# A change to a kernel

A Trainium2 kernel in raw Bass. Each change is traced through the code before it is run; then its result is given, and at the end why.

## The inputs

From the reference program:

~~~python
kernel_name = 'mk_prb_d2_jaxref_r8_28e499'
~~~

The reference program's inputs, by name, type and shape:

~~~text
L0_attn_x: float32 [32, 256, 128]
L0_attn_rms_w: float32 [128]
L0_attn_in_proj: float32 [128, 512]
L0_attn_conv_w: float32 [256, 4]
L0_attn_conv_b: float32 [256]
L0_attn_x_proj: float32 [256, 40]
L0_attn_dt_w: float32 [8, 256]
L0_attn_dt_b: float32 [256]
L0_attn_A_log: float32 [256, 16]
L0_attn_D: float32 [256]
L0_attn_out_proj: float32 [256, 128]
L0_ffn_Wr: float32 [128, 8]
L0_ffn_br: float32 [8]
L0_ffn_W1: float32 [8, 128, 512]
L0_ffn_b1: float32 [8, 512]
L0_ffn_W2: float32 [8, 512, 128]
L0_ffn_b2: float32 [8, 128]
L1_attn_Wq_down: float32 [128, 1024]
L1_attn_Wk_down: float32 [128, 1024]
L1_attn_Wv_down: float32 [128, 1024]
L1_attn_Wq_up_c: float32 [64, 4]
L1_attn_Wq_up_e: float32 [64, 4]
L1_attn_Wk_up_c: float32 [64, 4]
L1_attn_Wk_up_e: float32 [64, 4]
L1_attn_Wv_up: float32 [64, 8]
L1_attn_Wc: float32 [128, 128]
L1_ffn_wg: float32 [128, 128]
L1_ffn_we: float32 [128, 128, 128]
~~~

## The kernel

This version passes the check below. Parts that the changes do not touch are left out, as marked.

~~~python
from contextlib import ExitStack
import numpy as np
import concourse.bass as bass
from concourse import mybir
F32 = mybir.dt.float32
BF16 = mybir.dt.bfloat16
ALU = mybir.AluOpType
ACT = mybir.ActivationFunctionType
AX = mybir.AxisListType
P = 128
NTOK = 32 * 256
NT = NTOK // P
D = 128
L = 256
EPS = 1e-5
T0 = 512
J0 = T0 // P
IT0 = NTOK // T0
HALF = 2
S = 16
NQ = 4
CB = P // NQ
DB = P // CB
TILES = HALF * NQ * DB
SLOTS = TILES // 2
RANK = 8
E0 = 8
FB = 4
# ... lines 29 to 32 left out
        self.sem, self.per = sem, per
    def at(self, c, k):
        return c * self.per + (2 * self.per + k)
def layer0(nc, ctx, t, dram, scratch):
    def sb(name, shape, dt=F32):
        return ctx.enter_context(nc.sbuf_tensor(name, shape, dt))
    def signal(name, per):
        return Signal(ctx.enter_context(nc.semaphore(name)), per)
    def sem(name):
        return ctx.enter_context(nc.semaphore(name))
# ... lines 43 to 45 left out
    ident, wvg = t["ident"], t["wvg"]
    inproj = sb("inproj", [P, 4 * P]); rmsw = sb("rmsw", [P, 1])
# ... lines 48 to 50 left out
    Wr = sb("Wr", [P, E0]); br = sb("br", [P, E0]); W1 = sb("W1", [P, E0, FB * P]); b1 = sb("b1", [P, E0, FB])
    W2 = sb("W2", [P, E0, FB, D]); b2 = sb("b2", [J0 * E0, J0, D])
# ... lines 53 to 55 left out
    XI = sb("XI", [P, J0, D]); XN = sb("XN", [P, J0, D]); XQ = sb("XQ", [P, J0, D]); XO = sb("XO", [P, J0, D])
    xrT = sb("xrT", [P, T0]); dtB = sb("dtB", [P, T0])
    xch = sb("xch", [P, HALF, T0]); th = sb("th", [P, HALF, T0]); tz = sb("tz", [P, HALF, T0]); soft = sb("soft", [P, HALF, T0])
    umax, lnw, one_w, tanhz = xch, th, tz, xch
    delta, dx = soft, tz
    lg = sb("lg", [P, J0, E0]); pe_ = sb("pe_", [P, J0, E0]); pr = sb("pr", [P, J0, E0]); g4 = sb("g4", [P, 3, J0])
    gt = sb("gt", [P, J0, E0, E0]); eq = sb("eq", [P, J0, E0, E0]); cnt = sb("cnt", [P, J0, E0]); cum = sb("cum", [P, J0, E0])
    xnT = sb("xnT", [P, 2, T0]); xi = sb("xi", [P, 2, HALF, T0]); z0 = sb("z0", [P, T0]); z1 = sb("z1", [P, 2, T0])
    y = sb("y", [P, HALF, T0]); FF = sb("FF", [P, 2, J0, D])
    gate = sb("gate", [P, 2, J0, E0]); gT = sb("gT", [J0 * E0, 2, P])
    REP = sb("REP", [P, 2, HALF, DB, T0])
    DR, DX = REP[:, 0], REP[:, 1]
    BC = sb("BC", [P, 2, 4, T0]); dBx = sb("dBx", [P, 2, 2, T0]); PR = sb("PR", [P, 2 * DB, T0])
    hT = sb("hT", [P, 2, FB, T0])
    dA = ctx.enter_context(nc.psum_tensor("dA", [P, 3, T0], F32))
    YS = ctx.enter_context(nc.psum_tensor("YS", [P, T0], F32))
    UP = [ctx.enter_context(nc.psum_tensor(f"UP{i}", [P, 512], F32)) for i in range(2)]
# ... lines 73 to 86 stand in the diff
    bc_loaded = [signal(f"bc_loaded{i}", 16 * NQ) for i in range(2)]
    dr_loaded = [signal(f"dr_loaded{i}", 16 * NQ) for i in range(HALF)]; dx_loaded = [signal(f"dx_loaded{i}", 16 * NQ) for i in range(HALF)]
    xo_stored = signal("xo_stored", 16)
    wloaded = sem("wloaded"); dloaded = sem("dloaded"); wT = sem("wT"); wTc = sem("wTc"); wE = sem("wE"); stat_step2 = sem("stat_step2")
    root_done2 = sem("root_done2"); loaded = sem("loaded"); xloaded = [sem(f"xloaded{i}") for i in range(XC + 1)]; zeroed = sem("zeroed"); stat_step = sem("stat_step")
    root_done = sem("root_done"); prep = sem("prep"); aexp = sem("aexp"); paced = sem("paced0"); sp_paced = sem("sp_paced")
    block = ctx.enter_context(nc.Block())
    loads = [
        (rmsw[:], dram["L0_attn_rms_w"].rearrange("(p a) -> p a", a=1)),
        (inproj[:], dram["L0_attn_in_proj"]),
# ... lines 97 to 116 left out
    wloads = [
# ... lines 118 to 123 left out
    WD, WDT = flat[:, 0:3 * HEADS * LAT].rearrange("p (n c) -> p n c", n=3), flat[:, 3 * HEADS * LAT:4 * HEADS * LAT]
    BD = PR[:].rearrange("p a b -> p (a b)")[:, 0:3 * 4 * DH].rearrange("p (n r h d) -> p n r h d", n=3, r=2, h=2)
    dloads = [(WD[:, n, :], dram[f"L1_attn_W{k}_down"]) for n, k in enumerate("qkv")]
    for hh in range(2):
        rows = slice(LAT * hh, LAT * hh + LAT)
        for n, k in enumerate("qk"):
            c_, e_ = dram[f"L1_attn_W{k}_up_c"], dram[f"L1_attn_W{k}_up_e"]
            dloads += [(BD[rows, n, 0, hh, 0:4], c_), (BD[rows, n, 0, hh, 4:8], e_)]
            pair = e_.rearrange("l (i two) -> l i two", two=2)
            dst = BD[rows, n, 1, hh, 4:8].rearrange("p (i two) -> p i two", two=2)
            dloads += [(dst[:, :, 0:1], pair[:, :, 1:2]), (dst[:, :, 1:2], pair[:, :, 0:1])]
        dloads += [(BD[rows, 2, 0, hh, :], dram["L1_attn_Wv_up"])]
# ... lines 136 to 159 stand in the diff
    @block.sync
    def _(sp):
        xd = tokens(dram["L0_attn_x"].rearrange("b t d -> (b t) d"))
        sp.dma_start(X0[:, 0:J0, :], xd[:, 0:J0, :]).then_inc(xloaded[0], 16)
        sp.wait_ge(zeroed, 1)
        for dst, src in loads:
            sp.dma_start(dst, src, allow_slow_non_contiguous=True).then_inc(loaded, 16)
        for g in range(XC):
            tiles = slice(J0 + g * XT, J0 + (g + 1) * XT)
# ... lines 169 to 175 left out
        def load_bc(g, src):
            for r in range(NQ):
                row = 8 * r + 4 * g
                sp.dma_start(BC[CB * r:CB * r + CB, g, :, :], src[row:row + 4, :].unsqueeze(0).to_broadcast([CB, 4, T0])).then_inc(bc_loaded[g].sem, 16)
# ... lines 180 to 183 left out
        def load_dx(h, n, q):
            sp.wait_ge(dbx_ready.sem, dbx_ready.at(n - 1, 8 * h + 8))
            sp.wait_ge(e_stored.sem, e_stored.at(n, 16))
# ... lines 187 to 192 stand in the diff
        def save(it):
# ... lines 194 to 232 stand in the diff
    @block.tensor
    def _(pe):
        for s in (front, upf, downf, sumf, outf):
            pe.sem_inc(s.sem, 2 * s.per)
        pe.wait_ge(loaded, LOADED)
        pe.wait_ge(prep, 1)
        def project(n, part):
            if part == 0:
                pe.wait_ge(dloaded, 16 * len(dloads))
                if n:
                    pe.wait_ge(wTc, 2 * n)
                for b in range(8):
                    last = nc.tensor.transpose(dA[:, 0:2, :].rearrange("p h t -> p (h t)")[:, b * P:(b + 1) * P], WD[:, n, b * P:(b + 1) * P], ident[:])
                last.then_inc(wT, 1)
            else:
                pe.wait_ge(wTc, 2 * n + 1)
                for b in range(8):
# ... lines 250 to 267 stand in the diff
            last.then_inc(downf.sem, 1)
        def add_states(b, it):
            q = b % NQ
            pe.wait_ge(prod_done.sem, prod_done.at(it, DB * b + DB))
            if q == 0:
                pe.wait_ge(ev_done.sem, ev_done.at(it, b // NQ))
            for j in range(DB):
# ... lines 275 to 286 stand in the diff
                for h in range(HALF):
                    last = nc.tensor.matmul(FRO[:, j * P:(j + 1) * P], y[:, h, j * P:(j + 1) * P], outproj[:, h, :],
                                            start=False, stop=(h == 1))
# ... lines 290 to 355 stand in the diff
        def between(s):
            if PROJ0 <= s < PROJ0 + 6:
# ... lines 358 to 365 stand in the diff
            act.sem_inc(s.sem, 2 * s.per)
        def roots(tiles, stat_step, root_done):
# ... lines 368 to 373 left out
        nc.scalar.activation(A[:], A[:], ACT.Exp).then_inc(aexp, 1)
# ... lines 375 to 387 left out
        def between(s):
# ... lines 389 to 393 left out
        def make_da(k, it):
            if k >= TILES:
                k, it = k - TILES, it + 1
            h, q, j = place(k)
            if k % (NQ * DB) == 0:
                act.wait_ge(dr_loaded[h].sem, dr_loaded[h].at(it, 16 * NQ))
            act.wait_ge(prod_done.sem, prod_done.at(it, LAST_IN_BANK.get(k, k - 2)))
            nc.scalar.activation(dA[:, k % 3, :], DR[:, h, j, :], ACT.Exp, scale=A[:, h, j, q:q + 1]).then_inc(da_ready.sem, 1)
        def relu(e, it, f):
# ... lines 403 to 409 stand in the diff
                relu(E0, -1, f)
# ... lines 411 to 486 stand in the diff
            pool.sem_inc(s.sem, 2 * s.per)
        nc.gpsimd.memset(PR[:, 0, 0:3 * 4 * DH], 0.0)
        nc.gpsimd.memset(b2[:], 0.0).then_inc(zeroed, 1)
        pool.wait_ge(stat_step, 21)
        pool.wait_ge(prep, 1)
        def make_dbx(s, it):
            if s >= SLOTS:
                s, it = s - SLOTS, it + 1
            h, q, j = place(2 * s)
            if s % (SLOTS // 2) == 0:
                pool.wait_ge(dx_loaded[h].sem, dx_loaded[h].at(it, 16 * NQ))
            if h == 0 and q % 2 == 0 and j == 0:
                pool.wait_ge(bc_loaded[q // 2].sem, bc_loaded[q // 2].at(it, 16 * NQ))
            pool.wait_ge(scan_done.sem, scan_done.at(it, 2 * s - 2))
            nc.gpsimd.tensor_tensor(dBx[:, s % 2], DX[:, h, j:j + 2, :], BC[:, q // 2, q % 2, :].unsqueeze(1).to_broadcast([P, 2, T0]),
                                    ALU.mult).then_inc(dbx_ready.sem, 1)
        def times_z(h, it, par):
# ... lines 504 to 534 stand in the diff
            elif s == 6:
# ... lines 536 to 542 stand in the diff
                nc.gpsimd.tensor_tensor(eq[:], eq[:], tri, ALU.mult).then_inc(rank_step.sem, 1)
                pool.wait_ge(rank_step.sem, rank_step.at(n, 1))
# ... lines 545 to 556 stand in the diff
        for s in (conv_step, gate_step, z_done, xi_done, log_step, delta_done, scan_done, prod_done, ev_done, x_done, restat, acc_done):
            dve.sem_inc(s.sem, 2 * s.per)
# ... lines 559 to 575 left out
        def between(s):
# ... lines 577 to 595 left out
        def scan(k, it):
            dve.wait_ge(da_ready.sem, da_ready.at(it, k + 1))
            if k % 2 == 0:
                dve.wait_ge(dbx_ready.sem, dbx_ready.at(it, k // 2 + 1))
            for b in range(T0 // L):
                h = dA[:, k % 3, b * L:(b + 1) * L]
                last = nc.vector.tensor_tensor_scan(h, h, dBx[:, k // 2 % 2, k % 2, b * L:(b + 1) * L], 0.0, ALU.mult, ALU.add)
            last.then_inc(scan_done.sem, 1)
        def times_c(k, it):
            q = place(k)[1]
            dve.wait_ge(scan_done.sem, scan_done.at(it, k + 1))
            if k % DB == 0:
                dve.wait_ge(sumf.sem, sumf.at(it, k // DB - 1))
                dve.wait_ge(bc_loaded[q // 2].sem, bc_loaded[q // 2].at(it, 16 * NQ))
            nc.vector.tensor_tensor(PR[:, k % (2 * DB), :], dA[:, k % 3, :], BC[:, q // 2, 2 + q % 2, :], ALU.mult).then_inc(prod_done.sem, 1)
        def evacuate(h, it, par):
# ... lines 612 to 630 stand in the diff
        def restatistic(it):
            dve.wait_ge(x_done.sem, x_done.at(it, 1))
# ... lines 633 to 662 stand in the diff
        def seqs(ap):
            return ap.rearrange("p (b l) -> p b l", l=L)
        def over(v, n=E0):
            return v.unsqueeze(2).to_broadcast([P, J0, n])
        def fore(s, n, q):
            def gstep(ins, k):
                ins.then_inc(gate_step.sem, 1)
# ... lines 670 to 677 stand in the diff
                    if k > 1:
# ... lines 679 to 694 stand in the diff
                dve.wait_ge(rank_step.sem, rank_step.at(n - 1, 3))
# ... lines 696 to 720 stand in the diff
                nc.vector.scalar_tensor_tensor(z1[:, q, :], tanhz[:, 1, :], 1.0, FRO[:], ALU.add, ALU.mult).then_inc(z_done.sem, 1)
        pipeline(fore, lambda: None, slot, end, dve, between)
        dve.wait_ge(restat.sem, restat.at(IT0 - 1, 1))
J1 = L // P
NSEQ = NTOK // L
HEADS, LAT, DH = 16, 64, 8
# ... lines 727 to 761 left out
def layer1(nc, ctx, t, dram, scratch):
    def sb(name, shape, dt=F32):
        return ctx.enter_context(nc.sbuf_tensor(name, shape, dt))
    def signal(name, per):
        return Signal(ctx.enter_context(nc.semaphore(name)), per)
    def sem(name):
        return ctx.enter_context(nc.semaphore(name))
    X, ident, identb, WE, carry = t["X"], t["ident"], t["identb"], t["WE"], t["carry"]
# ... lines 770 to 777 left out
    XN = sb("XN2", [P, 2, J1, D]); XM = sb("XM2", [P, J1, D]); xnT = sb("xnT2", [P, L])
# ... lines 779 to 802 left out
    xn_ready = signal("xn_ready1", 2); rest = signal("rest1", 3); v_placed = signal("v_placed", 1)
# ... lines 804 to 816 left out
    def schedule(eng, norm=None, front=None, split=None, pass1=None, maxima=None, pass2=None, values=None, epilogue=None):
# ... lines 818 to 820 left out
        def step(c, par, normed=True, fronted=True, passed1=True, passed2=True, closed=True):
# ... lines 822 to 872 left out
    def _(sp):
        x1 = scratch["x1"].rearrange("(i p) d -> p i d", p=P)
        sp.dma_start(X[:, 0:FEW, :], x1[:, 0:FEW, :]).then_inc(x_loaded[0], 16)
        for dst, src in loads:
# ... lines 877 to 893 left out
        def load(half, c, par):
            sp.wait_ge(p2.sem, p2.at(c - 2, 2 * half + 2))
            heads = slice(half * HEADS // 2, (half + 1) * HEADS // 2)
            src = parts_d[par].rearrange("(h d) (r q t) -> d r q h t", d=DH, r=3, q=2)
# ... lines 898 to 906 left out
        def front(k, c, par):
# ... lines 908 to 919 left out
        schedule(sp, norm=norm, front=front, split=split, pass1=pass1, maxima=maxima)
# ... lines 921 to 925 left out
    def _(pe):
# ... lines 927 to 931 left out
        def front(k, c, par):
# ... lines 933 to 1047 left out
        schedule(pe, front=front, pass1=pass1, maxima=maxima, pass2=pass2, values=values, epilogue=epilogue)
    @block.scalar
    def _(act):
# ... lines 1051 to 1055 left out
        def front(k, c, par):
# ... lines 1057 to 1089 left out
        schedule(act, front=front, split=split, maxima=maxima, pass2=pass2, values=values, epilogue=epilogue)
# ... lines 1091 to 1128 left out
    def _(dve):
# ... lines 1130 to 1141 left out
        def front(k, c, par):
# ... lines 1143 to 1225 left out
        schedule(dve, front=front, pass1=pass1, epilogue=epilogue)
        dve.wait_ge(offs, NT)
def experts1(nc, ctx, t, dram, scratch, out):
    def sb(name, shape, dt=F32):
        return ctx.enter_context(nc.sbuf_tensor(name, shape, dt))
    def sem(name):
        return ctx.enter_context(nc.semaphore(name))
    X, ident, WE, carry, iota = t["X"], t["ident"], t["WE"], t["carry"], t["iota"]
# ... lines 1234 to 1416 left out
def build(nc, dram, out):
    def scr(name, shape, dt):
        return nc.dram_tensor(name, shape, dt, kind="Internal").ap()
# ... lines 1420 to 1432 left out
        t = {"ident": sb("ident", [P, P]), "identb": sb("identb", [P, P], BF16),
             "stats": sb("stats", [P, NT, 6]), "wvg": sb("wvg", [P, 2 * P])}
# ... lines 1435 to 1438 left out
        t.update(X=sb("X", [P, NT, D]), WE=sb("WE", [P, E1, D]), carry=sb("carry", [P, 2, P]), EF=sb("EF", [P, NT, 2]), EU=sb("EU", [P, NT, 2], U32),
                 LG=sb("LG", [P, NT, 2]), LOC=sb("LOC", [P, NT, 2]), off=sb("off", [P, NT]), iota=sb("iota", [P, P]))
# ... lines 1441 to 1448 left out
def kernel(**inputs):
# ... lines 1450 to 1454 left out
    arrays, dram = {}, {}
    for name, a in given.items():
        arrays[f"in_{name}"] = a
        dram[name] = nc.dram_tensor(f"in_{name}", a.shape, mybir.dt.from_np(a.dtype), kind="ExternalInput").ap()
# ... lines 1459 to 1462 left out
~~~

## The check

Each version is built for the chip and then run in the instruction-level simulator with its race detector on. The run must end, and the outputs must be finite and agree with the reference within bounds. A version can fail by a data race, a semaphore race, a deadlock, NaN or inf, wrong values, a read of memory that it has not written, or a refusal by the build. The simulator fills memory that was never written with NaN and refuses most reads of bytes that still belong to an earlier tile. The race detector takes semaphore waits and drains, with what follows from them, as order. Queue order serves between TensorE's matmuls and transposes, except in the row-tile case below; on another engine it does not order a compute instruction's write after an earlier compute instruction's read, whatever the distance. It also counts as data races, when nothing orders them, two engines on one PSUM bank and 32-partition quadrant, reads included; two matmuls from different row tiles of one tiling mode into one bank and quadrant; and two Pool instructions in which different Q7 cores both read or both write the same 16 partitions, the cores being counted from each operand's start partition. A wait on an engine's compute instruction covers its earlier compute instructions. Most reads of SBUF or PSUM bytes last written under another tensor's name are refused, padding included.

## Change 1, to the kernel above

~~~diff
--- before.py
+++ after.py
@@ -73,14 +73,14 @@
     DN = ctx.enter_context(nc.psum_tensor("DN", [P, 512], F32))
     FRO = ctx.enter_context(nc.psum_tensor("FRO", [P, 512], F32))
     front = signal("front", 11)
-    upf = signal("upf", E0 * FB); downf = signal("downf", E0); sumf = signal("sumf", HALF * NQ); outf = signal("outf", 1)
+    upf = signal("upf", E0 * FB); downf = signal("downf", 2 * E0); sumf = signal("sumf", HALF * NQ); outf = signal("outf", 1)
     xT_copied = signal("xT_copied", 2); tap_done = signal("tap_done", 2); tanh_x = signal("tanh_x", 1); tanh_z = signal("tanh_z", 2)
     gexp = signal("gexp", 1); gT_copied = signal("gT_copied", 1); dt_copied = signal("dt_copied", 1); u_done = signal("u_done", 2)
     sp_done = signal("sp_done", 3); relu_done = signal("relu_done", E0 * FB); da_ready = signal("da_ready", TILES)
     conv_step = signal("conv_step", 6); gate_step = signal("gate_step", 12); z_done = signal("z_done", 2); xi_done = signal("xi_done", 1)
     log_step = signal("log_step", 2); delta_done = signal("delta_done", 1)
     scan_done = signal("scan_done", TILES); prod_done = signal("prod_done", TILES)
-    ev_done = signal("ev_done", HALF); x_done = signal("x_done", 1); restat = signal("restat", 1); acc_done = signal("acc_done", E0)
+    ev_done = signal("ev_done", HALF); x_done = signal("x_done", 1); restat = signal("restat", 1); acc_done = signal("acc_done", 2 * E0)
     xn_ready = signal("xn_ready", 4); dbx_ready = signal("dbx_ready", SLOTS); yz_done = signal("yz_done", HALF)
     dx_done = signal("dx_done", 1); rank_step = signal("rank_step", 3); r_done = signal("r_done", 1)
     xi_loaded = signal("xi_loaded", 16); b_stored = signal("b_stored", 16); d_stored = signal("d_stored", 16); e_stored = signal("e_stored", 16)
@@ -136,24 +136,33 @@
     FIRST, OTHERS = slice(0, J0), slice(J0, NT)
     STATS_END = 2 * XC
     PROJ0 = 8
+    EARLY = 4
     def place(k):
         return k // (NQ * DB), k // DB % NQ, k % DB
-    def pipeline(fore, start, slot, end, eng, between=lambda s: None):
-        def nothing(s, n, q):
-            pass
+    def pipeline(fore, start, slot, end, eng, between=lambda s: None, rest=lambda s, it, **kind: None):
+        def iteration(it, par, **kind):
+            for s in range(SLOTS):
+                slot(s, it, par, **kind)
+                if not kind.get("final"):
+                    fore(s, it + 1, 1 - par)
+                    if s >= SLOTS - EARLY and not kind.get("last_front"):
+                        fore(s - SLOTS, it + 2, par)
+                rest(s, it, **kind)
+        for s in range(SLOTS - EARLY, SLOTS):
+            fore(s - SLOTS, 0, 0)
         for s in range(SLOTS):
             fore(s, 0, 0)
             between(s)
+            if s >= SLOTS - EARLY:
+                fore(s - SLOTS, 1, 1)
         start()
-        for s in range(SLOTS):
-            slot(s, 0, 0, fore, first=True)
-        with eng.Fori(0, IT0 // 2 - 1) as i:
+        iteration(0, 0, first=True)
+        with eng.Fori(0, IT0 // 2 - 2) as i:
             for k in range(2):
-                it, par = i * 2 + (1 + k), 1 - k
-                for s in range(SLOTS):
-                    slot(s, it, par, fore)
-        for s in range(SLOTS):
-            slot(s, IT0 - 1, 1, nothing, final=True)
+                iteration(i * 2 + (1 + k), 1 - k)
+        iteration(IT0 - 3, 1)
+        iteration(IT0 - 2, 0, last_front=True)
+        iteration(IT0 - 1, 1, final=True)
         end(IT0 - 1, 1)
     def tokens(ap):
         return ap.rearrange("(i p) d -> p i d", p=P)
@@ -187,6 +196,7 @@
             load_rep(DX, e_d[q], h, dx_loaded)
         def load_states(g, n, q):
             sp.wait_ge(dbx_ready.sem, dbx_ready.at(n - 1, 12 + 4 * g))
+            sp.sem_inc(sp_paced, 1)
             sp.wait_ge(prod_done.sem, prod_done.at(n - 1, 24 + 8 * g))
             sp.wait_ge(b_stored.sem, b_stored.at(n, 16))
             load_bc(g, b_d[q])
@@ -194,39 +204,46 @@
             sp.wait_ge(x_done.sem, x_done.at(it, 1))
             sp.sem_inc(sp_paced, 1)
             sp.dma_start(tokens(x1_d)[:, bass.ds(it * J0, J0), :], XO[:]).then_inc(xo_stored.sem, 16)
-        def slot(s, it, par, fore, first=False, final=False):
+        def load_x(n):
+            sp.wait_ge(xn_ready.sem, xn_ready.at(n - 1, 4))
+            sp.sem_inc(sp_paced, 1)
+            sp.dma_start(XI[:], xd[:, bass.ds(n * J0, J0), :]).then_inc(xi_loaded.sem, 16)
+        def slot(s, it, par, first=False, final=False, last_front=False):
             if s == 0:
+                load_states(1, it, par)
+                load_dx(1, it, par)
                 load_delta(1, it, par)
-                load_dx(1, it, par)
-                load_states(1, it, par)
-            if s == 6 and not first:
+            if s == 5 and not first:
                 save(it - 1)
-            fore(s, it + 1, 1 - par)
+            if s == 7 and not (final or last_front):
+                load_x(it + 2)
         def fore(s, n, q):
-            if s == 0:
-                sp.wait_ge(xn_ready.sem, xn_ready.at(n - 1, 4))
-                sp.sem_inc(sp_paced, 1)
-                sp.dma_start(XI[:], xd[:, bass.ds(n * J0, J0), :]).then_inc(xi_loaded.sem, 16)
-                if isinstance(n, int) and n == 0:
-                    for dst, src in wloads:
-                        sp.dma_start(dst, src, allow_slow_non_contiguous=True).then_inc(wloaded, 16)
-                    for dst, src in dloads:
-                        sp.dma_start(dst, src, allow_slow_non_contiguous=True).then_inc(dloaded, 16)
-                    for j in range(J0):
-                        sp.dma_start(b2[E0 * j:E0 * j + E0, j, :], dram["L0_ffn_b2"]).then_inc(wloaded, 16)
-            elif s == 8:
+            start = isinstance(n, int) and n == 0
+            if s == -EARLY and start:
+                load_x(0)
+                for dst, src in wloads:
+                    sp.dma_start(dst, src, allow_slow_non_contiguous=True).then_inc(wloaded, 16)
+                for dst, src in dloads:
+                    sp.dma_start(dst, src, allow_slow_non_contiguous=True).then_inc(dloaded, 16)
+                for j in range(J0):
+                    sp.dma_start(b2[E0 * j:E0 * j + E0, j, :], dram["L0_ffn_b2"]).then_inc(wloaded, 16)
+            elif s == 6:
                 sp.wait_ge(dt_copied.sem, dt_copied.at(n, 1))
                 sp.dma_start(b_d[q], dtB[0:2 * S, :]).then_inc(b_stored.sem, 16)
-            elif s == 12:
-                load_states(0, n, q)
+                if start:
+                    load_x(1)
+            elif s == 10:
                 sp.wait_ge(delta_done.sem, delta_done.at(n, 1))
                 sp.dma_start(d_d[q].rearrange("(h p) t -> p h t", p=P), delta[:]).then_inc(d_stored.sem, 16)
+            elif s == 11:
                 sp.wait_ge(dx_done.sem, dx_done.at(n, 1))
                 sp.dma_start(e_d[q].rearrange("(h p) t -> p h t", p=P), dx[:]).then_inc(e_stored.sem, 16)
-                if isinstance(n, int) and n == 0:
+                if start:
                     sp.wait_ge(stat_step2, 1)
                 load_delta(0, n, q)
                 load_dx(0, n, q)
+            elif s == 12:
+                load_states(0, n, q)
         pipeline(fore, lambda: None, slot, lambda it, par: save(it), sp)
         sp.wait_ge(xo_stored.sem, xo_stored.at(IT0 - 1, 16))
     LOADED = 16 * len(loads)
@@ -250,18 +267,18 @@
                     last = nc.tensor.matmul(YS[:, b * 32:b * 32 + 32], WDT[:, b * P:(b + 1) * P],
                                             BD[:, n, :, :, :].rearrange("p r h d -> p (r h d)"), start=True, stop=True)
                 last.then_inc(wE, 1)
-        def up(e, it, par):
+        def up(e, f, it, par):
             q = par if e < E0 else 1 - par
+            k = e * FB + f
             if e == E0:
                 pe.wait_ge(xT_copied.sem, xT_copied.at(it + 1, 2))
-            for f in range(FB):
-                k = e * FB + f
-                pe.wait_ge(relu_done.sem, relu_done.at(it, k - 1))
-                nc.tensor.matmul(UP[k % 2][:], W1[:, e % E0, f * P:(f + 1) * P], xnT[:, q, :], start=True, stop=True).then_inc(upf.sem, 1)
-        def down(e, it):
+            pe.wait_ge(relu_done.sem, relu_done.at(it, k - 1))
+            nc.tensor.matmul(UP[k % 2][:], W1[:, e % E0, f * P:(f + 1) * P], xnT[:, q, :], start=True, stop=True).then_inc(upf.sem, 1)
+        def down(k, it):
+            e = k // 2
             pe.wait_ge(relu_done.sem, relu_done.at(it, (e + 1) * FB))
-            pe.wait_ge(acc_done.sem, acc_done.at(it, e))
-            for j in range(J0):
+            pe.wait_ge(acc_done.sem, acc_done.at(it, k))
+            for j in range(2 * (k % 2), 2 * (k % 2) + 2):
                 for f in range(FB):
                     last = nc.tensor.matmul(DN[:, j * P:(j + 1) * P], hT[:, e % 2, f, j * P:(j + 1) * P], W2[:, e, f, :],
                                             start=(f == 0), stop=(f == FB - 1))
@@ -275,12 +292,9 @@
                 last = nc.tensor.matmul(YS[CB * j:CB * j + CB, :], fold[:], PR[:, (DB * b + j) % (2 * DB), :],
                                         start=(q == 0), stop=(q == NQ - 1), tile_position=(0, CB * j))
             last.then_inc(sumf.sem, 1)
-        def output(it, par, last_one=False, more=True):
-            if not last_one:
-                pe.wait_ge(gT_copied.sem, gT_copied.at(it + 1, 1))
-                if more:
-                    pe.wait_ge(conv_step.sem, conv_step.at(it + 2, 6))
-            pe.wait_ge(x_done.sem, x_done.at(it - 1, 1))
+        def output(it, par, front_done):
+            front_done()
+            pe.wait_ge(gT_copied.sem, gT_copied.at(it, 1))
             pe.wait_ge(yz_done.sem, yz_done.at(it, 2))
             for j in range(J0):
                 nc.tensor.matmul(FRO[:, j * P:(j + 1) * P], gT[:, par, :], b2[:, j, :], start=True, stop=False)
@@ -290,66 +304,72 @@
             last.then_inc(outf.sem, 1)
         def start():
             pe.wait_ge(wloaded, 16 * (len(wloads) + J0))
-            up(E0, -1, 1)
-        def slot(s, it, par, fore, first=False, final=False):
-            if s % 2 == 1:
-                down(s // 2, it)
-            else:
-                if not (final and s == SLOTS - 2):
-                    up(s // 2 + 1, it, par)
+            for f in range(FB):
+                up(E0, f, -1, 1)
+        def slot(s, it, par, first=False, final=False, last_front=False):
+            e, f = s // 2 + 1, 2 * (s % 2)
+            if not (final and e == E0):
+                up(e, f, it, par)
+            if s % 2 == 0:
                 if s:
                     add_states(s // 2 - 1, it)
                 elif not first:
                     add_states(HALF * NQ - 1, it - 1)
-            if s == 4 and not first:
-                output(it - 1, 1 - par, more=not final)
-            fore(s, it + 1, 1 - par)
+            if not (final and e == E0):
+                up(e, f + 1, it, par)
+            if s == 3 and not first:
+                if final:
+                    output(it - 1, 1 - par, lambda: pe.wait_ge(gT_copied.sem, gT_copied.at(it, 1)))
+                else:
+                    output(it - 1, 1 - par, lambda: pe.wait_ge(conv_step.sem, conv_step.at(it + 1, 6)))
+        def rest(s, it, first=False, final=False, last_front=False):
+            down(s, it)
         def fore(s, n, q):
-            if s == 1:
+            if s == -2:
                 pe.wait_ge(xn_ready.sem, xn_ready.at(n, 2))
                 pe.wait_ge(gT_copied.sem, gT_copied.at(n - 1, 1))
                 for j in range(J0):
                     last = nc.tensor.transpose(FRO[:, j * P:(j + 1) * P], XQ[:, j, :], ident[:])
                 last.then_inc(front.sem, 1)
-            elif s == 2 or s == 3:
-                if s == 2:
-                    pe.wait_ge(xT_copied.sem, xT_copied.at(n, 1))
-                else:
-                    pe.wait_ge(conv_step.sem, conv_step.at(n, 3))
-                nc.tensor.matmul(FRO[:], inproj[:, (s - 2) * P:(s - 1) * P], xrT[:], start=True, stop=True).then_inc(front.sem, 1)
-            elif s == 5:
-                pe.wait_ge(xn_ready.sem, xn_ready.at(n, 3))
+            elif s == -1:
+                pe.wait_ge(xT_copied.sem, xT_copied.at(n, 1))
+                nc.tensor.matmul(FRO[:], inproj[:, 0:P], xrT[:], start=True, stop=True).then_inc(front.sem, 1)
+            elif s == 1:
+                pe.wait_ge(conv_step.sem, conv_step.at(n, 3))
+                nc.tensor.matmul(FRO[:], inproj[:, P:2 * P], xrT[:], start=True, stop=True).then_inc(front.sem, 1)
+            elif s == 4:
+                pe.wait_ge(xi_done.sem, xi_done.at(n, 1))
                 pe.wait_ge(conv_step.sem, conv_step.at(n, 6))
                 pe.wait_ge(x_done.sem, x_done.at(n - 2, 1))
-                for j in range(J0):
-                    last = nc.tensor.transpose(FRO[:, j * P:(j + 1) * P], XN[:, j, :], ident[:])
-                last.then_inc(front.sem, 1)
-            elif s == 6:
-                pe.wait_ge(xT_copied.sem, xT_copied.at(n, 2))
-                for j in range(J0):
-                    last = nc.tensor.matmul(FRO[:, j * E0:(j + 1) * E0], xnT[:, q, j * P:(j + 1) * P], Wr[:], start=True, stop=True)
-                last.then_inc(front.sem, 1)
-            elif s == 7:
-                pe.wait_ge(xi_done.sem, xi_done.at(n, 1))
-                pe.wait_ge(gate_step.sem, gate_step.at(n, 1))
                 for h in range(HALF):
                     last = nc.tensor.matmul(FRO[0:DT_AT + RANK, :], xproj[:, h, :], xi[:, q, h, :], start=(h == 0), stop=(h == 1))
                 last.then_inc(front.sem, 1)
-            elif s == 8 or s == 9:
-                h = s - 8
+            elif s == 5 or s == 6:
+                h = s - 5
                 if h == 0:
                     pe.wait_ge(dt_copied.sem, dt_copied.at(n, 1))
                 else:
                     pe.wait_ge(u_done.sem, u_done.at(n, 1))
                 nc.tensor.matmul(FRO[:], dtw[DT_AT:DT_AT + RANK, h * P:(h + 1) * P], dtB[DT_AT:DT_AT + RANK, :], start=True, stop=True).then_inc(front.sem, 1)
-            elif s == 10 or s == 12:
-                h = (s - 10) // 2
+            elif s == 7:
+                pe.wait_ge(xn_ready.sem, xn_ready.at(n, 3))
+                pe.wait_ge(u_done.sem, u_done.at(n, 2))
+                for j in range(J0):
+                    last = nc.tensor.transpose(FRO[:, j * P:(j + 1) * P], XN[:, j, :], ident[:])
+                last.then_inc(front.sem, 1)
+            elif s == 8:
+                pe.wait_ge(xT_copied.sem, xT_copied.at(n, 2))
+                for j in range(J0):
+                    last = nc.tensor.matmul(FRO[:, j * E0:(j + 1) * E0], xnT[:, q, j * P:(j + 1) * P], Wr[:], start=True, stop=True)
+                last.then_inc(front.sem, 1)
+            elif s == 10 or s == 11:
+                h = s - 10
                 if h == 0:
-                    pe.wait_ge(u_done.sem, u_done.at(n, 2))
+                    pe.wait_ge(gate_step.sem, gate_step.at(n, 1))
                 else:
                     pe.wait_ge(z_done.sem, z_done.at(n, 1))
                 nc.tensor.matmul(FRO[:], inproj[:, (2 + h) * P:(3 + h) * P], xrT[:], start=True, stop=True).then_inc(front.sem, 1)
-            elif s == 14:
+            elif s == 13:
                 pe.wait_ge(gate_step.sem, gate_step.at(n, 12))
                 pe.wait_ge(z_done.sem, z_done.at(n, 2))
                 nc.tensor.transpose(FRO[0:J0 * E0, 0:P], gate[:, q].rearrange("p j e -> p (j e)"), ident[:]).then_inc(front.sem, 1)
@@ -358,8 +378,8 @@
                 project((s - PROJ0) // 2, (s - PROJ0) % 2)
         def end(it, par):
             add_states(HALF * NQ - 1, it)
-            output(it, par, last_one=True)
-        pipeline(fore, start, slot, end, pe, between)
+            output(it, par, lambda: pe.wait_ge(x_done.sem, x_done.at(it - 1, 1)))
+        pipeline(fore, start, slot, end, pe, between, rest)
     @block.scalar
     def _(act):
         for s in (xT_copied, tap_done, tanh_x, tanh_z, gexp, gT_copied, dt_copied, u_done, sp_done, relu_done, da_ready):
@@ -403,7 +423,7 @@
             k = e * FB + f
             act.wait_ge(upf.sem, upf.at(it, k + 1))
             if f == 0:
-                act.wait_ge(downf.sem, downf.at(it, e - 1))
+                act.wait_ge(downf.sem, downf.at(it, 2 * (e - 1)))
             nc.scalar.activation(hT[:, e % 2, f, :], UP[k % 2][:], ACT.Relu, bias=b1[:, e % E0, f:f + 1]).then_inc(relu_done.sem, 1)
         def start():
             for f in range(FB):
@@ -411,76 +431,71 @@
             act.wait_ge(wTc, 6)
             make_da(TILES, -1)
             make_da(TILES + 1, -1)
-        def slot(s, it, par, fore, first=False, final=False):
-            ups = s % 2 == 0 and not (final and s == SLOTS - 2)
-            more = not (final and s == SLOTS - 1)
-            if ups:
-                relu(s // 2 + 1, it, 0)
-            if more:
+        def slot(s, it, par, first=False, final=False, last_front=False):
+            if not (final and s // 2 + 1 == E0):
+                relu(s // 2 + 1, it, 2 * (s % 2))
+            if not (final and s == SLOTS - 1):
                 make_da(2 * s + 2, it)
-            if ups:
-                relu(s // 2 + 1, it, 1)
-            fore(s, it + 1, 1 - par)
-            if ups:
-                relu(s // 2 + 1, it, 2)
-            if more:
+        def rest(s, it, first=False, final=False, last_front=False):
+            if not (final and s // 2 + 1 == E0):
+                relu(s // 2 + 1, it, 2 * (s % 2) + 1)
+            if not (final and s == SLOTS - 1):
                 make_da(2 * s + 3, it)
-            if ups:
-                relu(s // 2 + 1, it, 3)
         def delta_input(h, n):
-            act.wait_ge(front.sem, front.at(n, 7 + h))
+            act.wait_ge(front.sem, front.at(n, 5 + h))
             nc.scalar.activation(umax[:, h, :], FRO[:], ACT.Relu, bias=dtb[:, h:h + 1])
             nc.scalar.activation(soft[:, h, :], FRO[:], ACT.Abs, bias=dtb[:, h:h + 1]).then_inc(u_done.sem, 1)
         def fore(s, n, q):
-            if s == 2:
+            if s == -1:
                 act.wait_ge(front.sem, front.at(n, 1))
                 nc.scalar.copy(xrT[:], FRO[:]).then_inc(xT_copied.sem, 1)
-            elif s == 3 or s == 4:
-                b = s - 3
+            elif s == 0 or s == 2:
+                b = s // 2
                 if b == 0:
                     act.wait_ge(z_done.sem, z_done.at(n - 1, 2))
                 act.wait_ge(front.sem, front.at(n, 2 + b))
                 nc.scalar.activation(xch[:, b, :], FRO[:], ACT.Identity, scale=convw[:, b, 3:4], bias=convb[:, b:b + 1]).then_inc(tap_done.sem, 1)
-            elif s == 5:
+            elif s == 3:
                 act.wait_ge(conv_step.sem, conv_step.at(n, 6))
                 act.wait_ge(delta_done.sem, delta_done.at(n - 1, 1))
                 nc.scalar.activation(th[:], xch[:], ACT.Tanh).then_inc(tanh_x.sem, 1)
-            elif s == 6:
-                act.wait_ge(upf.sem, upf.at(n - 2, E0 * FB))
+            elif s == 5:
                 act.wait_ge(front.sem, front.at(n, 4))
-                nc.scalar.copy(xnT[:, q, :], FRO[:]).then_inc(xT_copied.sem, 1)
-            elif s == 8:
-                act.wait_ge(gate_step.sem, gate_step.at(n, 3))
-                nc.scalar.activation(pe_[:], lg[:], ACT.Exp).then_inc(gexp.sem, 1)
-                act.wait_ge(front.sem, front.at(n, 6))
                 act.wait_ge(b_stored.sem, b_stored.at(n - 1, 16))
                 nc.scalar.copy(dtB[0:DT_AT + RANK, :], FRO[0:DT_AT + RANK, :]).then_inc(dt_copied.sem, 1)
-            elif s == 9:
+            elif s == 6:
                 act.wait_ge(xi_done.sem, xi_done.at(n, 1))
                 act.wait_ge(d_stored.sem, d_stored.at(n - 1, 16))
                 act.wait_ge(dx_done.sem, dx_done.at(n - 1, 1))
                 delta_input(0, n)
-            elif s == 10:
+            elif s == 7:
                 delta_input(1, n)
+            elif s == 8:
+                act.wait_ge(upf.sem, upf.at(n - 2, E0 * FB))
+                act.wait_ge(front.sem, front.at(n, 7))
+                nc.scalar.copy(xnT[:, q, :], FRO[:]).then_inc(xT_copied.sem, 1)
                 act.wait_ge(u_done.sem, u_done.at(n, 2))
                 nc.scalar.activation(soft[:], soft[:], ACT.Exp, scale=-1.0).then_inc(sp_done.sem, 1)
                 act.wait_ge(sp_done.sem, sp_done.at(n, 1))
                 act.wait_ge(e_stored.sem, e_stored.at(n - 1, 16))
                 nc.scalar.activation(one_w[:], soft[:], ACT.Identity, bias=1.0).then_inc(sp_done.sem, 1)
-            elif s == 11:
+            elif s == 9:
                 act.wait_ge(sp_done.sem, sp_done.at(n, 2))
                 nc.scalar.activation(lnw[:], one_w[:], ACT.Ln).then_inc(sp_done.sem, 1)
-            elif s == 12 or s == 13:
-                h = s - 12
+            elif s == 10:
+                act.wait_ge(gate_step.sem, gate_step.at(n, 3))
+                nc.scalar.activation(pe_[:], lg[:], ACT.Exp).then_inc(gexp.sem, 1)
+            elif s == 11 or s == 12:
+                h = s - 11
                 if h == 0:
                     act.wait_ge(delta_done.sem, delta_done.at(n, 1))
                 act.wait_ge(front.sem, front.at(n, 9 + h))
                 nc.scalar.activation(tanhz[:, h, :], FRO[:], ACT.Tanh, scale=0.5).then_inc(tanh_z.sem, 1)
-            elif s == 15:
+            elif s == 14:
                 act.wait_ge(outf.sem, outf.at(n - 2, 1))
                 act.wait_ge(front.sem, front.at(n, 11))
                 nc.scalar.copy(gT[:, q, :], FRO[0:J0 * E0, 0:P]).then_inc(gT_copied.sem, 1)
-        pipeline(fore, start, slot, lambda it, par: None, act, between)
+        pipeline(fore, start, slot, lambda it, par: None, act, between, rest)
     @block.gpsimd
     def _(pool):
         for s in (xn_ready, dbx_ready, yz_done, dx_done, rank_step, r_done):
@@ -504,31 +519,30 @@
             pool.wait_ge(ev_done.sem, ev_done.at(it, h + 1))
             pool.wait_ge(z_done.sem, z_done.at(it, h + 1))
             nc.gpsimd.tensor_tensor(y[:, h, :], y[:, h, :], z0[:] if h == 0 else z1[:, par, :], ALU.mult).then_inc(yz_done.sem, 1)
-        def slot(s, it, par, fore, first=False, final=False):
+        def slot(s, it, par, first=False, final=False, last_front=False):
             if not (final and s + 1 >= SLOTS):
                 make_dbx(s + 1, it)
-            if s == 1 and not first:
+            if s == 2 and not first:
                 times_z(1, it - 1, 1 - par)
             if s == 9:
                 times_z(0, it, par)
-            fore(s, it + 1, 1 - par)
         def end(it, par):
             times_z(1, it, par)
         def fore(s, n, q):
             def wide(v):
                 return v[:, bass.ds(n * J0, J0)].unsqueeze(2).to_broadcast([P, J0, D])
-            if s == 0:
+            if s == -4:
                 if isinstance(n, int) and n == 1:
                     pool.wait_ge(stat_step2, 21)
-                pool.wait_ge(front.sem, front.at(n - 1, 4))
+                pool.wait_ge(front.sem, front.at(n - 1, 7))
                 pool.wait_ge(xi_loaded.sem, xi_loaded.at(n, 16))
                 pool.sem_inc(paced, 1)
                 nc.gpsimd.tensor_tensor(XN[:], XI[:], wide(mean), ALU.subtract).then_inc(xn_ready.sem, 1)
-            elif s == 1:
+            elif s == -3:
                 pool.wait_ge(xn_ready.sem, xn_ready.at(n, 1))
                 pool.sem_inc(paced, 1)
                 nc.gpsimd.tensor_tensor(XQ[:], XN[:], wide(q1), ALU.mult).then_inc(xn_ready.sem, 1)
-            elif s == 2:
+            elif s == -2:
                 pool.wait_ge(xn_ready.sem, xn_ready.at(n, 2))
                 pool.sem_inc(paced, 1)
                 nc.gpsimd.tensor_tensor(XN[:], XN[:], wide(rstd), ALU.mult).then_inc(xn_ready.sem, 1)
@@ -536,7 +550,13 @@
                 pool.wait_ge(xn_ready.sem, xn_ready.at(n, 3))
                 pool.wait_ge(x_done.sem, x_done.at(n - 2, 1))
                 nc.gpsimd.tensor_tensor(FF[:, q], XN[:], XI[:], ALU.add).then_inc(xn_ready.sem, 1)
-            elif s == 8:
+            elif s == 9:
+                pool.wait_ge(log_step.sem, log_step.at(n, 1))
+                nc.gpsimd.tensor_tensor(umax[:], umax[:], soft[:], ALU.subtract).then_inc(r_done.sem, 1)
+            elif s == 10:
+                pool.wait_ge(delta_done.sem, delta_done.at(n, 1))
+                nc.gpsimd.tensor_tensor(dx[:], delta[:], xi[:, q], ALU.mult).then_inc(dx_done.sem, 1)
+            elif s == 11:
                 other = pr[:].unsqueeze(2).to_broadcast([P, J0, E0, E0])
                 tri = tri8[:].rearrange("p (e o) -> p e o", o=E0).unsqueeze(1).to_broadcast([P, J0, E0, E0])
                 pool.wait_ge(gate_step.sem, gate_step.at(n, 8))
@@ -545,12 +565,6 @@
                 nc.gpsimd.tensor_tensor(gt[:], gt[:], eq[:], ALU.add).then_inc(rank_step.sem, 1)
                 pool.wait_ge(rank_step.sem, rank_step.at(n, 2))
                 nc.gpsimd.tensor_tensor(eq[:], gt[:], other, ALU.mult).then_inc(rank_step.sem, 1)
-            elif s == 11:
-                pool.wait_ge(log_step.sem, log_step.at(n, 1))
-                nc.gpsimd.tensor_tensor(umax[:], umax[:], soft[:], ALU.subtract).then_inc(r_done.sem, 1)
-            elif s == 12:
-                pool.wait_ge(delta_done.sem, delta_done.at(n, 1))
-                nc.gpsimd.tensor_tensor(dx[:], delta[:], xi[:, q], ALU.mult).then_inc(dx_done.sem, 1)
         pipeline(fore, lambda: make_dbx(SLOTS, -1), slot, end, pool)
     @block.vector
     def _(dve):
@@ -612,19 +626,20 @@
             dve.wait_ge(sumf.sem, sumf.at(it, NQ * h + NQ))
             dve.wait_ge(outf.sem, outf.at(it - 1, 1))
             nc.vector.scalar_tensor_tensor(y[:, h, :], xi[:, par, h, :], Dp[:, h:h + 1], YS[:], ALU.mult, ALU.add).then_inc(ev_done.sem, 1)
-        def accumulate(e, it, par):
-            dve.wait_ge(downf.sem, downf.at(it, e + 1))
-            if e == 0:
+        def accumulate(k, it, par):
+            e = k // 2
+            dve.wait_ge(downf.sem, downf.at(it, k + 1))
+            if k == 0:
                 dve.wait_ge(xn_ready.sem, xn_ready.at(it, 4))
-            else:
-                dve.wait_ge(acc_done.sem, acc_done.at(it, e))
-            for j in range(J0):
+            elif k > 1:
+                dve.wait_ge(acc_done.sem, acc_done.at(it, k - 1))
+            for j in range(2 * (k % 2), 2 * (k % 2) + 2):
                 last = nc.vector.scalar_tensor_tensor(FF[:, par, j, :], DN[:, j * P:(j + 1) * P], gate[:, par, j, e:e + 1], FF[:, par, j, :],
                                                       ALU.mult, ALU.add)
             last.then_inc(acc_done.sem, 1)
         def store(it, par):
             dve.wait_ge(outf.sem, outf.at(it, 1))
-            dve.wait_ge(acc_done.sem, acc_done.at(it, E0))
+            dve.wait_ge(acc_done.sem, acc_done.at(it, 2 * E0))
             dve.wait_ge(xo_stored.sem, xo_stored.at(it - 1, 16))
             dve.wait_ge(restat.sem, restat.at(it - 1, 1))
             nc.vector.tensor_tensor(XO[:], FRO[:].rearrange("p (j d) -> p j d", d=D), FF[:, par], ALU.add).then_inc(x_done.sem, 1)
@@ -633,30 +648,25 @@
             for j in range(J0):
                 last = nc.vector.bn_stats(stats[:, bass.ds(it * J0 + j, 1), :].rearrange("p o s -> p (o s)"), XO[:, j, :])
             last.then_inc(restat.sem, 1)
-        def slot(s, it, par, fore, first=False, final=False):
+        def slot(s, it, par, first=False, final=False, last_front=False):
             scan(2 * s, it)
             if s:
-                times_c(2 * s - 1, it)
+                accumulate(s - 1, it, par)
             elif not first:
-                times_c(TILES - 1, it - 1)
+                accumulate(SLOTS - 1, it - 1, 1 - par)
+            times_c(2 * s, it)
             scan(2 * s + 1, it)
-            if s and s % 2 == 0:
-                accumulate(s // 2 - 1, it, par)
-            elif s == 0 and not first:
-                accumulate(E0 - 1, it - 1, 1 - par)
-            if s == 1 and not first:
-                evacuate(1, it - 1, 1 - par)
             if s == 9:
                 evacuate(0, it, par)
+            elif s == 1 and not first:
+                evacuate(1, it - 1, 1 - par)
+            elif s == 4 and not first:
+                store(it - 1, 1 - par)
+            times_c(2 * s + 1, it)
             if s == 5 and not first:
-                store(it - 1, 1 - par)
-            if s == 6 and not first:
                 restatistic(it - 1)
-            fore(s, it + 1, 1 - par)
-            times_c(2 * s, it)
         def end(it, par):
-            times_c(TILES - 1, it)
-            accumulate(E0 - 1, it, par)
+            accumulate(SLOTS - 1, it, par)
             evacuate(1, it, par)
             store(it, par)
             restatistic(it)
@@ -670,8 +680,8 @@
                 dve.wait_ge(gate_step.sem, gate_step.at(n, k))
             other = pr[:].unsqueeze(2).to_broadcast([P, J0, E0, E0])
             this = pr[:].unsqueeze(3).to_broadcast([P, J0, E0, E0])
-            if s == 3 or s == 4:
-                b = s - 3
+            if s == 0 or s == 2:
+                b = s // 2
                 dve.wait_ge(tap_done.sem, tap_done.at(n, 1 + b))
                 src, dst = seqs(FRO[:]), seqs(xch[:, b, :])
                 for k in range(1, 4):
@@ -679,16 +689,24 @@
                         dve.wait_ge(conv_step.sem, conv_step.at(n, 3 * b + k - 1))
                     nc.vector.scalar_tensor_tensor(dst[:, :, k:], src[:, :, :L - k], convw[:, b, 3 - k:4 - k], dst[:, :, k:],
                                                    ALU.mult, ALU.add).then_inc(conv_step.sem, 1)
-            elif s == 6:
+            elif s == 3:
                 dve.wait_ge(tanh_x.sem, tanh_x.at(n, 1))
                 nc.vector.scalar_tensor_tensor(xi[:, q], th[:], 1.0, xch[:], ALU.add, ALU.mult).then_inc(xi_done.sem, 1)
-            elif s == 7:
-                dve.wait_ge(front.sem, front.at(n, 5))
+            elif s == 8:
+                dve.wait_ge(sp_done.sem, sp_done.at(n, 2))
+                nc.vector.scalar_tensor_tensor(soft[:], one_w[:], -1.0, soft[:], ALU.add, ALU.subtract).then_inc(log_step.sem, 1)
+            elif s == 9:
+                dve.wait_ge(front.sem, front.at(n, 8))
                 gstep(nc.vector.tensor_tensor(lg[:], FRO[:, 0:J0 * E0].rearrange("p (j e) -> p j e", e=E0),
                                               br[:].unsqueeze(1).to_broadcast([P, J0, E0]), ALU.add), 1)
                 gstep(nc.vector.tensor_reduce(g4[:, 0, :], lg[:], AX.X, ALU.max), 2)
                 nc.vector.tensor_tensor(lg[:], lg[:], over(g4[:, 0, :]), ALU.subtract).then_inc(gate_step.sem, 1)
-            elif s == 8:
+                dve.wait_ge(sp_done.sem, sp_done.at(n, 3))
+                nc.vector.scalar_tensor_tensor(lnw[:], one_w[:], 1.0, lnw[:], ALU.is_gt, ALU.mult).then_inc(log_step.sem, 1)
+                dve.wait_ge(log_step.sem, log_step.at(n, 2))
+                dve.wait_ge(r_done.sem, r_done.at(n, 1))
+                nc.vector.tensor_tensor(delta[:], umax[:], lnw[:], ALU.add).then_inc(delta_done.sem, 1)
+            elif s == 10:
                 dve.wait_ge(gexp.sem, gexp.at(n, 1))
                 gstep(nc.vector.tensor_reduce(g4[:, 1, :], pe_[:], AX.X, ALU.add), 4)
                 gstep(nc.vector.reciprocal(g4[:, 2, :], g4[:, 1, :]), 5)
@@ -696,25 +714,17 @@
                 gstep(nc.vector.tensor_tensor(pr[:], pe_[:], over(g4[:, 2, :]), ALU.mult), 6)
                 nc.vector.tensor_tensor(gt[:], other, this, ALU.is_gt).then_inc(gate_step.sem, 1)
                 nc.vector.tensor_tensor(eq[:], other, this, ALU.is_equal).then_inc(gate_step.sem, 1)
-            elif s == 10:
+            elif s == 11:
+                dve.wait_ge(tanh_z.sem, tanh_z.at(n, 1))
+                dve.wait_ge(yz_done.sem, yz_done.at(n - 1, 1))
+                nc.vector.scalar_tensor_tensor(z0[:], tanhz[:, 0, :], 1.0, FRO[:], ALU.add, ALU.mult).then_inc(z_done.sem, 1)
+            elif s == 12:
                 dve.wait_ge(rank_step.sem, rank_step.at(n, 3))
                 nc.vector.tensor_reduce(cnt[:], gt[:], AX.X, ALU.add)
                 gstep(nc.vector.tensor_reduce(cum[:], eq[:], AX.X, ALU.add), 9)
                 gstep(nc.vector.tensor_scalar(cum[:], cum[:], TOP_P, None, ALU.is_lt), 10)
                 gstep(nc.vector.scalar_tensor_tensor(cum[:], cnt[:], 1.5, cum[:], ALU.is_lt, ALU.max), 11)
                 nc.vector.tensor_tensor(gate[:, q], pr[:], cum[:], ALU.mult).then_inc(gate_step.sem, 1)
-            elif s == 11:
-                dve.wait_ge(sp_done.sem, sp_done.at(n, 2))
-                nc.vector.scalar_tensor_tensor(soft[:], one_w[:], -1.0, soft[:], ALU.add, ALU.subtract).then_inc(log_step.sem, 1)
-            elif s == 12:
-                dve.wait_ge(sp_done.sem, sp_done.at(n, 3))
-                nc.vector.scalar_tensor_tensor(lnw[:], one_w[:], 1.0, lnw[:], ALU.is_gt, ALU.mult).then_inc(log_step.sem, 1)
-                dve.wait_ge(log_step.sem, log_step.at(n, 2))
-                dve.wait_ge(r_done.sem, r_done.at(n, 1))
-                nc.vector.tensor_tensor(delta[:], umax[:], lnw[:], ALU.add).then_inc(delta_done.sem, 1)
-                dve.wait_ge(tanh_z.sem, tanh_z.at(n, 1))
-                dve.wait_ge(yz_done.sem, yz_done.at(n - 1, 1))
-                nc.vector.scalar_tensor_tensor(z0[:], tanhz[:, 0, :], 1.0, FRO[:], ALU.add, ALU.mult).then_inc(z_done.sem, 1)
             elif s == 13:
                 dve.wait_ge(tanh_z.sem, tanh_z.at(n, 2))
                 dve.wait_ge(yz_done.sem, yz_done.at(n - 2, 2))
~~~

### Trace

1. The hunks, in order.
 - Signals: `downf` and `acc_done` now have 16 counts per iteration.
 - `pipeline`: EARLY=4, slots -4..-1 run for `it + 2`, a `rest` hook is added, and three iterations are peeled.
 - sync: `load_x` is separate, `load_states` goes first in slot 0, and fore steps shift.
 - PE: `up` is per f, `down` takes half a bank (DN), `output` is at slot 3, and the FRO order changes to xi before the router.
 - Act: relu and `make_da` are split, and fore is renumbered.
 - Pool: XN/XQ move to slots -4..-2, the rank work to 11, r to 9, dx to 10.
 - DVE: half accumulates, `times_c(2s+1)` in its own slot, `store` at 4, `restatistic` at 5, xi at fore 3.

2. Trip counts. CB=32, DB=4, TILES=32, SLOTS=16, IT0=16. `Fori(0, 6)` gives it=1..12 with par 1,0. The peeled iterations are 13 (par 1), 14 (0) and 15 (1). Early fronts: n=0 before the first loop, n=1 in the prologue, n=it+2 for it=0..13, so 2..15. The parity of `it + 2` equals par. Each n has its slots -4..-1 and 0..15 once.

3. `front` counts on PE: slots -2,-1,1,4,5,6,7,8,10,11,13 give 1..11. The waiters are Act -1:1, 0/2:2,3, 5:4, 6/7:5,6, 8:7, 11/12:9,10, 14:11; DVE 9:8; Pool -4: 7 of n-1. All match their producers.

4. FRO, write after read.
 - Slot 1 waits `conv_step 3`, which follows `tap_done`.
 - Output (slot 3) waits `conv_step.at(it + 1, 6)`.
 - Slot 4 waits `x_done.at(n - 2, 1)`, the store of it-1.
 - Slot 5 waits `dt_copied`, 6 `u_done 1`, 7 `u_done 2`, 8 `xT_copied 2`, 10 `gate_step 1`, 11 `z_done 1`, 13 `z_done 2`.
 - The next -2 waits `gT_copied.at(n - 1, 1)`.
 - The final output waits the last gT copy, and the end output waits `x_done` of it-1.
 Act and DVE never read FRO together: `tap_done` and `tanh_z` separate them.

5. Could PE at slot 3 hang in `output`? conv 6 comes from DVE fore(2), fed by Act fore(2) and PE fore(1). `yz_done.at(it-1, 2)` comes from Pool slot 2, fed by DVE `evacuate(1)` in slot 1, fed by `add_states(7)` in PE slot 0, which needs prod 32 from DVE slot 15. All are earlier.

6. The expert ring. `down(k)` waits `acc_done.at(it, k)`. `accumulate(s-1)` sits in DVE slot s and `down(s)` in PE rest(s). For k=0 the wait is for all 16 of the previous iteration, given by `accumulate(SLOTS - 1, it - 1)` in slot 0. DVE therefore never reads the DN bank while PE writes. `accumulate` waits `acc_done.at(it, k - 1)`, which is k-2 complete, the same j pair. k=1 touches an untouched pair, already covered by `xn_ready 4` at k=0. Relu f=0 waits `2 * (e - 1)`: both halves of e-2, the last user of `hT[e % 2]`.

7. `up` at k=4e+f waits relu count k-1. At even s the first needs relu (e-1,2), Act slot s-1; the second needs (e-1,3), rest(s-1). At odd s the needs are (e,0) and (e,1), both from s-1. At start k=32 waits 63 against the initial 64, and k=34 waits 65, given by Act's first relu. `xnT[q]` is rewritten after `upf.at(n-2, 32)`, so all e<8 readers are done.

8. dA. `make_da(2s+3)` needs prod 2s+1, `times_c(2s)` in DVE slot s, which does not need that tile. Wrapped tile 1 needs at most prod 32, now in DVE slot 15, earlier than before. PR: `times_c(2s)` at even s waits sumf s/2-1, from PE slot s-2.

9. Is xi overwritten too early? DVE fore(3) for it+1 writes `xi[:, q]`, the parity that `evacuate(1, it-1)` reads in slot 1. Store, whose `outf` wait used to stand between, now comes in slot 4. Queue order on DVE is not enough for this write after read. However, slot 2 issues `scan(4)` after the evacuation, and `times_c(4)` waits `scan_done` 5; a wait on a later DVE instruction covers the evacuation. Pool's dx read of n-2 is covered by Act's `dx_done.at(n - 1, 1)` before the next `soft`, and that reaches DVE through `tanh_x`. The access is ordered.

10. The xch/th/tz/soft aliases. umax (Act 6) waits `xi_done`; tanhz waits `delta_done`; the next xch waits `z_done.at(n - 1, 2)`. th: the tanh waits `delta_done` of n-1. soft waits `d_stored` and `dx_done`; one_w waits `e_stored`. r at Pool 9 waits `log_step 1` (DVE 8), and delta at DVE 9 waits r. No cycle, since Pool 9 needs nothing from DVE's `fore(9)`.

11. XI and XN. `load_x(it+2)` at slot 7 waits `xn_ready.at(it+1, 4)`, Pool fore(6). Pool -4 at slot 12 waits `xi_loaded` of n, so Pool's own FF read of XN is complete through the SP chain, and PE's read through `front 7`. For n=1, `load_x(1)` stands at prologue slot 6 and waits xn_ready 4 of n=0: Pool fore(6), not blocked by SP. The last load is at it=13 for n=15.

12. Does Pool's `stat_step2` wait, now at prologue slot 12, close a cycle? Pool has no `between`; the statistics can run only in DVE's and Act's. DVE 12 needs Pool 11, already issued. Act reaches its negative step at slot 15 only after `between(15)`, and PE waits at 14 after its projections. The body of `between` is left out, but no printed later Pool step feeds DVE in the prologue.

13. DRAM and BC. `load_states(0)` at 12 waits prod 24 (DVE slot 11) and dbx 12. Slot 0 waits 16 and 32 of it-1, both already issued. make_dbx(16) at Pool slot 15 finds its loads issued at 11 and 12. The rewrite of `b_d[q]` at 6 follows SP's own waits on the consumers of n-2.

14. gate: written at DVE 12, read two iterations back by `accumulate`; store waited `acc_done` 16. gT waits `outf.at(n - 2, 1)`, issued at slot 3. rank_step and gate_step producers (9, 10, 11, 12) stand in order across Pool and DVE.

15. Weighing. Counts, parities and waits agree, and every cross-engine need points to an earlier position or an acyclic one in the same slot. The riskiest new access is the earlier xi write, closed by `dve.wait_ge(scan_done.sem, scan_done.at(it, k + 1))` in slot 2. A remaining risk lies in the left-out `between` bodies and the aliases of the prologue. The forecast is a pass.

Verdict before the run: it passes the check (chance of passing: 81 in 100).

### Result

The version passed the check. It also gave the right result on a Trainium2 chip.

## Why change 1 passed

A near version failed with a data race:

~~~text
PsumBankConflict: PSUM bank conflict (core 0): DVE READ(DN) and the earlier PE WRITE(DN) both use PSUM bank 6, partitions 0-31, and nothing orders them: the earlier instruction is PE instruction #98 and engine DVE is only synchronized with PE instructions through #83.
Prior Instruction I-684 :  PE Matmult out=[dt.float32@DN_set+384:[[512, 128], [1, 128]]] in=[dt.float32@W2_set+384:[[4096, 128], [1, 128]], dt.float32@hT_set+1920:[[4096, 128], [1, 128]]] start_tensor_calc=False stop_tensor_calc=True tile_size=(128, 128) tile_position=(0, 0)  update:S[downf]++1
[cut]
~~~

From that version to this one (the hunks that bear on the fault; 7 others are left out):

~~~diff
--- before.py
+++ after.py
@@ -275,10 +275,12 @@
             pe.wait_ge(relu_done.sem, relu_done.at(it, k - 1))
             nc.tensor.matmul(UP[k % 2][:], W1[:, e % E0, f * P:(f + 1) * P], xnT[:, q, :], start=True, stop=True).then_inc(upf.sem, 1)
-        def down(e, j, it):
+        def down(k, it):
+            e = k // 2
             pe.wait_ge(relu_done.sem, relu_done.at(it, (e + 1) * FB))
-            pe.wait_ge(acc_done.sem, acc_done.at(it, (e - 1) * J0 + j + 1))
-            for f in range(FB):
-                last = nc.tensor.matmul(DN[:, j * P:(j + 1) * P], hT[:, e % 2, f, j * P:(j + 1) * P], W2[:, e, f, :],
-                                        start=(f == 0), stop=(f == FB - 1))
+            pe.wait_ge(acc_done.sem, acc_done.at(it, k))
+            for j in range(2 * (k % 2), 2 * (k % 2) + 2):
+                for f in range(FB):
+                    last = nc.tensor.matmul(DN[:, j * P:(j + 1) * P], hT[:, e % 2, f, j * P:(j + 1) * P], W2[:, e, f, :],
+                                            start=(f == 0), stop=(f == FB - 1))
             last.then_inc(downf.sem, 1)
         def add_states(b, it):
@@ -623,15 +627,18 @@
             dve.wait_ge(outf.sem, outf.at(it - 1, 1))
             nc.vector.scalar_tensor_tensor(y[:, h, :], xi[:, par, h, :], Dp[:, h:h + 1], YS[:], ALU.mult, ALU.add).then_inc(ev_done.sem, 1)
-        def accumulate(e, j, it, par):
-            dve.wait_ge(downf.sem, downf.at(it, e * J0 + j + 1))
-            if e == 0:
+        def accumulate(k, it, par):
+            e = k // 2
+            dve.wait_ge(downf.sem, downf.at(it, k + 1))
+            if k == 0:
                 dve.wait_ge(xn_ready.sem, xn_ready.at(it, 4))
-            else:
-                dve.wait_ge(acc_done.sem, acc_done.at(it, (e - 1) * J0 + j + 1))
-            nc.vector.scalar_tensor_tensor(FF[:, par, j, :], DN[:, j * P:(j + 1) * P], gate[:, par, j, e:e + 1], FF[:, par, j, :],
-                                           ALU.mult, ALU.add).then_inc(acc_done.sem, 1)
+            elif k > 1:
+                dve.wait_ge(acc_done.sem, acc_done.at(it, k - 1))
+            for j in range(2 * (k % 2), 2 * (k % 2) + 2):
+                last = nc.vector.scalar_tensor_tensor(FF[:, par, j, :], DN[:, j * P:(j + 1) * P], gate[:, par, j, e:e + 1], FF[:, par, j, :],
+                                                      ALU.mult, ALU.add)
+            last.then_inc(acc_done.sem, 1)
         def store(it, par):
             dve.wait_ge(outf.sem, outf.at(it, 1))
-            dve.wait_ge(acc_done.sem, acc_done.at(it, E0 * J0))
+            dve.wait_ge(acc_done.sem, acc_done.at(it, 2 * E0))
             dve.wait_ge(xo_stored.sem, xo_stored.at(it - 1, 16))
             dve.wait_ge(restat.sem, restat.at(it - 1, 1))
~~~

The place most exposed was PSUM tensor `DN`, one 2 KiB bank that PE fills and DVE drains while the expert work is cut finer than once per expert. In the passing version, `pe.wait_ge(acc_done.sem, acc_done.at(it, k))` makes `down(k)` wait until every earlier half is accumulated. `dve.wait_ge(downf.sem, downf.at(it, k + 1))` makes the read follow the write. The two engines therefore alternate over the whole bank.

The near version waited `acc_done.at(it, (e - 1) * J0 + j + 1)`, which covers the previous expert only through quarter `j`. DVE waited `downf.at(it, e * J0 + j + 1)`, so it could read quarter `j` while PE filled later quarters. The message shows this: PE's write is `DN_set+384`, which is `j` = 3, with `W2_set+384` and `hT_set+1920` giving `e` = 0, `f` = 3. DVE was synchronized only through #83, and the write is #98. The read is not named; it is likely an `e` = 0 accumulate of an earlier quarter. Disjoint columns do not help. The rule is bank × 32-partition quadrant, stated by the message ("both use PSUM bank 6, partitions 0-31") and by the Trainium skill's PSUM page.

The trace in hindsight. The forecast was right. Step 6 decided it: `down(k)` waits for all k earlier halves, so "DVE therefore never reads the DN bank while PE writes" holds. Step 15 ranks the earlier `xi` write as riskiest; it is indeed closed, but the near version's fault was in `DN`. Step 8's wrapped tile rests on the unprinted `LAST_IN_BANK`, and step 12 on unprinted `between` bodies. The run settles both doubts for this build: no deadlock in the prologue and no reported race.

To carry over. When a PE-to-DVE handoff through one PSUM bank is split into column parts, check that each write waits for all earlier reads of that bank and each read for all issued writes, since waits per column range leave the bank conflict open.
